# A change to a kernel

A Trainium2 kernel in raw Bass. Each change is traced through the code before it is run; then its result is given, and at the end why.

## The inputs

From the reference program:

~~~python
kernel_name = 'mk_hybrid_d1_jaxref_r4_74d2f4'
~~~

The reference program's inputs, by name, type and shape:

~~~text
L0_attn_a_X: float32 [16, 512, 256]
L0_attn_a_Wq: float32 [256, 1024]
L0_attn_a_Wk: float32 [256, 1024]
L0_attn_a_Wv: float32 [256, 1024]
L0_attn_a_Wpost: float32 [1024, 256]
L0_attn_b_wq_w: float32 [256, 256]
L0_attn_b_wq_b: float32 [256]
L0_attn_b_wk_w: float32 [256, 256]
L0_attn_b_wk_b: float32 [256]
L0_attn_b_wv_w: float32 [256, 256]
L0_attn_b_wv_b: float32 [256]
L0_attn_b_wo_w: float32 [256, 256]
L0_attn_b_wo_b: float32 [256]
L0_ffn_W1: float32 [1024, 256]
L0_ffn_b1: float32 [1024]
L0_ffn_W2: float32 [256, 1024]
L0_ffn_b2: float32 [256]
~~~

## The kernel

This version passes the check below. Parts that the changes do not touch are left out, as marked.

~~~python
import concourse.bass as bass
from concourse import mybir
from contextlib import ExitStack
def hybrid_block_kernel(nc, X, WQ, WK, WV, WPOST, WB, BQK, BV, WO, BO, W1T, B1, W2T, B2, COS, SIN, X1, OUT):
    F32, F32R = mybir.dt.float32, mybir.dt.float32r
    ALU = mybir.AluOpType
    ACT = mybir.ActivationFunctionType
    AX = mybir.AxisListType
    P = 128
    BATCH, S, D = X.shape
    TB = S // P
    KT = D // P
    DA = WQ.shape[1]
    H = 16
    HA = DA // H
    HB = D // H
    PAIRS = H // 2
    FF = W1T.shape[1]
    FT = FF // P
    QUADS = H // 4
    EPS = 1e-5
    SCALE_A = float(HA) ** -0.5
    SCALE_B = float(HB) ** -0.5
    UNITS = 2 * H
    HS = S // 2
    KB = 1024
    ctx = ExitStack()
    with ctx:
# ... lines 29 to 31 left out
        def at(name, kb, shape, dt=F32):
            size = 4
            for n in shape[1:]:
                size *= n
            arena_end[0] = max(arena_end[0], kb * KB + size)
            assert arena_end[0] <= 206 * KB
            return nc.alloc_sbuf_tensor_at(name, shape, dt, offset=ARENA + int(kb * KB))
        ident = at("ident", 0, [P, P])
        rstd = at("rstd", 0.5, [P, TB])
# ... lines 41 to 49 stand in the diff
        wa_hi = at("wa_hi", 2, [P, KT, 3 * DA], F32R)
        wa_lo = at("wa_lo", 26, [P, KT, 3 * DA], F32R)
        wpost_hi = at("wpost_hi", 50, [P, DA // P, D], F32R)
        wpost_lo = at("wpost_lo", 58, [P, DA // P, D], F32R)
# ... lines 54 to 69 stand in the diff
        wb_lo = at("wb_lo", 24, [P, KT, 3 * D], F32R)
        wo = at("wo", 30, [P, QUADS, D])
        cos = at("cos", 34, [P, S])
        sin = at("sin", 36, [P, S])
# ... lines 74 to 94 left out
        h_hi = at("h_hi", 154, [P, FT, S], F32R)
        h_lo = at("h_lo", 170, [P, FT, S], F32R)
        qk_flat = (at("q_flat", 154, [P, 2, S]), at("k_flat", 158, [P, 2, S]))
        rot = (at("q_rot", 162, [P, 4, S]), at("k_rot", 170, [P, 4, S]))
# ... lines 99 to 108 stand in the diff
        ps_t = ps("ps_t", [P, 2, S])
        ps_o = ps("ps_o", [P, S])
        ps_m = ps("ps_m", [P, S])
        banks = [ps_t[:, 0, :], ps_t[:, 1, :], ps_m[:, :]]
        def sem(name):
            return ctx.enter_context(nc.semaphore(name))
        weights_in = sem("weights_in")
        matrix_in = [sem(f"matrix_in{i}") for i in range(4)]
# ... lines 117 to 123 stand in the diff
        ones_set = sem("ones_set")
        dve_step = sem("dve_step")
        a_x_in = sem("a_x_in")
        x_in = sem("x_in")
        a_x_out = sem("a_x_out")
# ... lines 129 to 131 left out
        a_stats_ready = sem("a_stats_ready")
# ... lines 133 to 143 left out
        a_qk_done = sem("a_qk_done")
# ... lines 145 to 147 left out
        a_exp_done = sem("a_exp_done")
        exp_done = sem("exp_done")
        recip_ready = sem("recip_ready")
        e_normed = sem("e_normed")
        a_values_done = sem("a_values_done")
# ... lines 153 to 163 left out
        max_in = [sem(f"max_in{i}") for i in range(PAIRS)]
# ... lines 165 to 167 left out
        rope_step = sem("rope_step")
        turned = sem("turned")
# ... lines 170 to 176 stand in the diff
        def passes(xs_hi, xs_lo, hi, lo):
            for k in range(KT):
                yield k, xs_hi, hi
                yield k, xs_hi, lo
            for k in range(KT):
                yield k, xs_lo, hi
        def feature_major(out, xs_hi, xs_lo, hi, lo, c0):
            todo = list(passes(xs_hi, xs_lo, hi, lo))
            for i, (k, xs, w) in enumerate(todo):
                last = nc.tensor.matmul(out, w[:, k, c0:c0 + P], xs[:, k, :], start=(i == 0), stop=(i == len(todo) - 1))
            return last
        def token_major(out, xs_hi, xs_lo, hi, lo, t, c0, n):
            todo = list(passes(xs_hi, xs_lo, hi, lo))
            for i, (k, xs, w) in enumerate(todo):
                last = nc.tensor.matmul(out, xs[:, k, t * P:(t + 1) * P], w[:, k, c0:c0 + n],
                                        start=(i == 0), stop=(i == len(todo) - 1))
            return last
        def bank(fill):
            return banks[fill % 3]
        def wait_filled(engine, fill):
            engine.wait_ge(bank_filled[fill % 3], fill // 3 + 1)
        def wait_emptied(engine, fill):
            engine.wait_ge(bank_freed[fill % 3], fill // 3 + 1)
# ... lines 200 to 216 stand in the diff
        todo_of = {}
        for s in range(BATCH):
            for k in range(KT):
# ... lines 220 to 238 stand in the diff
                    for k in range(4):
                        if table[half][k] + late(s, half) == slot - UNITS * s:
                            yield PAIRS * s + 4 * half + k
# ... lines 242 to 272 left out
        steps_of, fill_of, fills = {}, {}, 0
        for slot in range(FIRST_A, LAST + SHIFT):
# ... lines 275 to 291 left out
        for _, part, s in norms:
# ... lines 293 to 298 left out
        def last_use(s, pair):
            return UNITS * s + 8 * (pair // 2) + 6 + pair % 2 + 1
# ... lines 301 to 337 stand in the diff
                    sp.dma_start(cos[:, :], COS).then_inc(weights_in, 16)
                    sp.dma_start(sin[:, :], SIN).then_inc(weights_in, 16)
                    for rows, src in ((bv_rows, BV), (bo_rows, BO)):
                        sp.dma_start(rows[:, :], src.to_broadcast([P, D])).then_inc(weights_in, 16)
                    sp.wait_ge(consts_set, 1)
                    for j in range(4):
                        sp.dma_start(wo[32 * j:32 * j + HB, :, :], WO[j]).then_inc(weights_in, 16)
                def load_ahead(s):
                    if s:
                        sp.wait_ge(x_saved, 16 * s)
                    else:
                        sp.wait_ge(a_x_out, 16)
                        sp.wait_ge(res_ready, BATCH)
# ... lines 351 to 382 left out
                def max_rows(s, pair):
                    wait_emptied(sp, fill_of["max", "attn", pair, s])
# ... lines 385 to 387 left out
                sp.dma_start(xa_of(0), X[0, :, :].rearrange("(t p) d -> p t d", p=P)).then_inc(a_x_in, 16)
                for i, w in enumerate((WQ, WK, WV)):
                    sp.dma_start(wa_raw[:, :, i * DA:(i + 1) * DA],
                                 w.rearrange("(k p) n -> p k n", p=P)).then_inc(raw_in[i], 16)
                sp.dma_start(wpost_raw[:, :, :], WPOST.rearrange("(k p) n -> p k n", p=P)).then_inc(raw_in[3], 16)
                for slot in range(FIRST_A, LAST + SHIFT):
                    if slot < LAST_A:
                        for s in range(BATCH):
# ... lines 396 to 411 stand in the diff
                            if r == -113:
                                load_ahead(s)
# ... lines 414 to 423 left out
                sp.wait_ge(x_out, 16 * BATCH)
            @block.gpsimd
# ... lines 426 to 433 stand in the diff
                        .then_inc(parts_ready, 1)
                def a_residual(s):
                    pool.wait_ge(a_xn_ready, TB * (s + 1))
                    nc.gpsimd.tensor_tensor(xa_of(s), xa_of(s), xn_a[:, :, :], ALU.add).then_inc(res_ready, 1)
                def a_inverse_deviation(s):
# ... lines 439 to 446 stand in the diff
                    nc.gpsimd.tensor_tensor(rstd[:, :], rstd[:, :], minus_half[:, :], ALU.pow).then_inc(rstd_ready, 1)
                def add_bias(part, s):
                    pool.wait_ge(xn_ready, TB * (nth_norm[part, s] + 1))
                    if part == "ffn0" and s == 0:
                        pool.wait_ge(weights_in, 11 * 16)
                    nc.gpsimd.tensor_tensor(x_of[part][:, :, :], x_of[part][:, :, :],
                                            rows_of(bo_rows if part == "attn" else b2_rows), ALU.add).then_inc(biased, 1)
# ... lines 454 to 457 left out
                def rotate(n, s):
                    i, piece = n // 3, n % 3
                    if piece < 2:
                        wait_emptied(pool, fill_of["qk", "attn", 2 * i + piece, s])
                        half = qk_flat[i][:, piece, :]
                        for m, table in ((0, (cos, sin)[piece]), (2, (sin, cos)[piece])):
                            nc.gpsimd.tensor_tensor(rot[i][:, m + piece, :], half, table[:, :], ALU.mult).then_inc(rope_step, 1)
# ... lines 465 to 469 left out
                nc.gpsimd.memset(ident[:, :], 0.0).then_inc(ident_set, 1)
                pool.wait_ge(ident_set, 2)
                nc.gpsimd.affine_select(out=ident[:, :], in_=ident[:, :], compare_op=ALU.not_equal, fill=1.0,
# ... lines 473 to 480 stand in the diff
                            r = slot - UNITS * s
                            if r == POWER:
# ... lines 483 to 490 stand in the diff
                                hidden_low(part, i, s)
                        for piece, part, s in norm_steps.get(step - 1, []):
                            if piece == 2:
                                inverse_deviation(part, s)
                        for s in range(BATCH):
# ... lines 496 to 500 left out
                                rotate(ROTATE.index(r), s)
            @block.tensor
# ... lines 503 to 520 stand in the diff
                        fill = fill_of["turn", part, u]
                        if fill >= 3:
                            wait_emptied(pe, fill - 3)
# ... lines 524 to 546 stand in the diff
                    fill = fill_of[todo]
                    if fill >= 3:
                        wait_emptied(pe, fill - 3)
                    if s == 0 and kind != "gamma":
                        if kind == "x":
                            pe.wait_ge(ident_set, 3)
                        else:
                            pe.wait_ge(wa_split, {"qk": SPLIT_OF_PAIR[a >= 2][b % 2], "v": 3, "post": 6}[kind])
                    if kind == "x":
                        pe.wait_ge(a_xn_ready, TB * (s + 1))
                        for t in range(TB):
                            last = nc.tensor.transpose(bank(fill)[:, t * P:(t + 1) * P], xn_a[:, t, a * P:(a + 1) * P], ident[:, :])
                    elif kind == "qk":
                        if a == 0 and b == 0:
                            for k in range(KT):
                                wait_emptied(pe, fill_of["x", k, 0, s])
                        last = feature_major(bank(fill), xh_a, xl_a, wa_hi, wa_lo, b * DA + a * P)
# ... lines 564 to 581 stand in the diff
                    if block_ == 0:
                        pe.wait_ge(b_stacked[pair], 8 * 16 * (s + 1))
# ... lines 584 to 587 left out
                    for h in range(2):
                        rows = slice(64 * h, 64 * h + 48)
                        last = mm(ps_s[:, score_bank(u) + h, :], q_stack[rows, pair, block_ * P:(block_ + 1) * P], k_stack[rows, pair, :],
                                  start=True, stop=True)
                    last.then_inc(qk_done, 1)
# ... lines 593 to 616 left out
                def product(kind, part, i, s, fill):
# ... lines 618 to 652 left out
                    elif kind == "v":
                        last = token_major(half, xh, xl, wb_hi, wb_lo, i, 2 * D, D)
                    elif kind == "max":
                        pe.wait_ge(max_done, UNITS * s + 4 * i + 4)
                        last = nc.tensor.transpose(bank(fill)[0:8, 0:P], max_b[:, i % 2, :, :].rearrange("p h t -> p (h t)"),
                                                   ident[:, :])
                    elif kind == "sum":
                        pe.wait_ge(copied, QUADS * s + i + 1)
                        for t in range(TB):
                            last = nc.tensor.transpose(bank(fill)[:, t * P:(t + 1) * P], weighted[:, i % 2, t * P:(t + 1) * P],
                                                       ident[:, :])
                    else:
                        pe.wait_ge(widened, QUADS * s + i + 1)
                        for t in range(TB):
                            last = nc.tensor.transpose(bank(fill)[:, t * P:(t + 1) * P],
                                                       recip_wide[:, t, :, :].rearrange("p h w -> p (h w)"), ident[:, :])
                    if kind not in ("wo", "down", "v") or i % 2 == 1:
# ... lines 670 to 681 stand in the diff
                    if 0 <= u < UNITS_ALL:
                        scores(u)
                    if 0 <= u - L < UNITS_ALL:
                        turned_scores(u - L)
                    if (u - L) % 2 == 0 and 0 <= (u - L) // 2 - 1 < UNITS_ALL // 2:
# ... lines 687 to 689 left out
                            product(*todo)
            @block.scalar
# ... lines 692 to 711 stand in the diff
                    if kind == "x":
                        wait_filled(act, fill)
                        nc.scalar.activation(xh_a[:, a, :], bank(fill), ACT.Copy).then_inc(a_xh_ready, 1)
                    elif kind == "qk":
# ... lines 716 to 728 stand in the diff
                    nc.scalar.activation(heads_a[:, n % 6, :], heads_a[:, n % 6, :], ACT.Gelu).then_inc(gelu_done, 1)
                def exps(v):
# ... lines 731 to 735 left out
                def copy_values(n):
                    act.wait_ge(values_done, 4 * n + 4)
                    if n == 0:
                        act.wait_ge(a_x_out, 16 * BATCH)
                    if n >= 2:
                        wait_emptied(act, fill_of["recip", "attn", (n - 2) % QUADS, (n - 2) // QUADS])
                    nc.scalar.activation(weighted[:, n % 2, :], ps_o[:, :], ACT.Copy).then_inc(copied, 1)
                def empty(kind, part, i, s, fill):
                    if kind == "transpose":
                        wait_filled(act, fill)
                        nc.scalar.activation(xh[:, i, :], bank(fill), ACT.Copy).then_inc(xh_ready, 1)
# ... lines 747 to 775 left out
                def widen(i, s, fill):
                    wait_emptied(act, fill)
                    if s or i:
                        wait_filled(act, fill_of["recip", "attn", (i - 1) % QUADS, s - (i == 0)])
                    src = recip_b[:, i % 2, :, :].rearrange("p t (h o) -> p t h o", o=1)
                    nc.scalar.activation(recip_wide[:, :, :, :], src.to_broadcast([P, TB, 4, 32]), ACT.Copy).then_inc(widened, 1)
                def parts_high(i, half, s):
# ... lines 783 to 785 left out
                    if s == 0 and i == 1:
                        act.wait_ge(first_turned, half + 1)
                    else:
                        act.wait_ge(turned, 4 * s + 2 * i + half + (-1 if s else 1))
                    turned_half = rot[i][:, 2 * half, :]
                    if i == 0:
                        nc.scalar.activation(roped_q[:, 0, half, :], turned_half, ACT.Copy).then_inc(high_ready, 1)
                    else:
                        both = turned_half.rearrange("p (o s) -> p o s", o=1).to_broadcast([P, 2, S])
                        nc.scalar.activation(roped_k[:, 0:2, half, :], both, ACT.Copy).then_inc(high_ready, 1)
                for slot in range(FIRST_A, LAST + SHIFT):
# ... lines 797 to 806 stand in the diff
                                    for n in range(PAIRS * s + 4 * half, PAIRS * s + 4 * half + 4):
                                        a_gelu(n)
# ... lines 809 to 827 left out
            def _(dve):
                steps = [0]
                def link(ins):
                    steps[0] += 1
                    ins.then_inc(dve_step, 1)
                    dve.wait_ge(dve_step, steps[0])
                def a_statistics(s, first):
                    dve.wait_ge(a_x_in, 16 * (s + 1))
                    for t in (first, first + 1):
# ... lines 837 to 847 stand in the diff
                    dve.wait_ge(a_stats_ready, 2 * s + 2)
                    for t in range(TB):
                        ins = nc.vector.bn_aggr(mean_var[:, t, :], stats[:, t, :])
                    link(ins)
                    nc.vector.tensor_scalar(rstd[:, :], mean_var[:, :, 1], EPS, None, ALU.add).then_inc(a_var_ready, 1)
                def a_normalise(s, first):
# ... lines 854 to 856 left out
                    for t in (first, first + 1):
                        nc.vector.tensor_scalar(xn_a[:, t, :], xa_of(s)[:, t, :], mean_var[:, t, 0:1], rstd[:, t:t + 1],
# ... lines 859 to 877 stand in the diff
                    if kind == "x":
                        dve.wait_ge(a_xh_ready, KT * s + a + 1)
                        emptied(nc.vector.tensor_tensor(xl_a[:, a, :], bank(fill), xh_a[:, a, :], ALU.subtract), fill)
                    elif kind == "qk":
                        n = PAIRS * s + a
                        dve.wait_ge(hi_ready, 2 * n + b + 1)
                        ins = nc.vector.scalar_tensor_tensor(raw_a[:, n % 2, 2 * b + 1, :], bank(fill), SCALE_A if b == 0 else 1.0,
                                                             raw_a[:, n % 2, 2 * b, :], ALU.mult, ALU.subtract)
                        emptied(ins, fill)
# ... lines 887 to 908 stand in the diff
                    if k == 0:
                        for m in range(KT):
                            ins = nc.vector.tensor_copy(wb_hi[:, m, :], wb_raw[m][:, :])
                        ins.then_inc(weights_split, 1)
# ... lines 913 to 916 left out
                def absolute_sum(i):
                    dve.wait_ge(matrix_in[i], 16)
                    raw = (w1_raw, w2_raw)[i]
                    nc.vector.tensor_reduce(abs_sum[:, i:i + 1], raw[:, :, :].rearrange("p k n -> p (k n)"), AX.X, ALU.add,
                                            apply_absolute_value=True).then_inc(abs_summed, 1)
                def thresholds():
                    fill = fill_of["gamma", 0, 0, 0]
                    wait_filled(dve, fill)
                    ins = nc.vector.tensor_scalar(gamma[:, :], bank(fill)[:, 0:2], 1.0 / (D * FF), EPS, ALU.mult, ALU.add)
# ... lines 926 to 929 left out
                def quantise(i):
                    raw, w = ((w1_raw, w1), (w2_raw, w2))[i]
                    flat, out = raw[:, :, :].rearrange("p k n -> p (k n)"), w[:, :, :].rearrange("p k n -> p (k n)")
                    link(nc.vector.tensor_scalar(out, flat, half_gamma[:, 1, i:i + 1], None, ALU.is_lt))
                    nc.vector.scalar_tensor_tensor(out, flat, half_gamma[:, 0, i:i + 1], out, ALU.is_gt, ALU.subtract)\
                        .then_inc(weights_ready, 1)
                def set_key_ones():
# ... lines 937 to 943 stand in the diff
                    nc.vector.tensor_scalar(bqk[:, 0:2], bqk_raw[:, 0:2], SCALE_B, None, ALU.mult)
                    nc.vector.tensor_copy(bqk[:, 2:4], bqk_raw[:, 2:4]).then_inc(weights_ready, 1)
                def statistics(part, s, t):
                    if part == "ffn0":
                        dve.wait_ge(x_in, 16 * (s + 1))
                    else:
                        kind, of = ("down", "ffn0") if part == "attn" else ("wo", "ffn1")
                        wait_emptied(dve, fill_of[kind, of, t, s])
                    for t in (t, t + 1):
                        ins = nc.vector.bn_stats(stats[:, t, :], x_of[part][:, t, :])
                    ins.then_inc(stats_ready, 1)
                def aggregate(part, s):
                    dve.wait_ge(stats_ready, 2 * nth_norm[part, s] + 2)
                    for t in range(TB):
                        ins = nc.vector.bn_aggr(mean_var[:, t, :], stats[:, t, :])
                    link(ins)
                    nc.vector.tensor_scalar(rstd[:, :], mean_var[:, :, 1], EPS, None, ALU.add).then_inc(var_ready, 1)
# ... lines 961 to 986 left out
                def empty(kind, part, i, s, fill):
# ... lines 988 to 1005 left out
                    elif kind == "sum":
                        wait_filled(dve, fill)
                        sums = bank(fill).rearrange("p (t h w) -> p t h w", h=4, w=32)[:, :, :, HB]
# ... lines 1009 to 1012 left out
                def empty_low(kind, part, i, s, fill):
                    if kind == "transpose":
                        dve.wait_ge(xh_ready, KT * nth_norm[part, s] + i + 1)
                        emptied(nc.vector.tensor_tensor(xl[:, i, :], bank(fill), xh[:, i, :], ALU.subtract), fill)
                    elif kind == "max":
                        dve.wait_ge(m_high, PAIRS * s + i + 1)
                        emptied(nc.vector.tensor_tensor(m_rows[0:8, i % 2, 1, :], bank(fill)[0:8, 0:P], m_rows[0:8, i % 2, 0, :],
# ... lines 1020 to 1035 stand in the diff
                            r = slot - UNITS * s
                            if r in STATS:
                                a_statistics(s, 2 * STATS.index(r))
                            if r == AGGREGATE:
# ... lines 1040 to 1086 left out
    half, tokens = 8, 512
# ... lines 1088 to 1113 left out
~~~

## The check

Each version is built for the chip and then run in the instruction-level simulator with its race detector on. The run must end, and the outputs must be finite and agree with the reference within bounds. A version can fail by a data race, a semaphore race, a deadlock, NaN or inf, wrong values, a read of memory that it has not written, or a refusal by the build. The simulator fills memory that was never written with NaN and refuses most reads of bytes that still belong to an earlier tile. The race detector takes semaphore waits and drains, with what follows from them, as order. Queue order serves between TensorE's matmuls and transposes, except in the row-tile case below; on another engine it does not order a compute instruction's write after an earlier compute instruction's read, whatever the distance. It also counts as data races, when nothing orders them, two engines on one PSUM bank and 32-partition quadrant, reads included; two matmuls from different row tiles of one tiling mode into one bank and quadrant; and two Pool instructions in which different Q7 cores both read or both write the same 16 partitions, the cores being counted from each operand's start partition. A wait on an engine's compute instruction covers its earlier compute instructions. Most reads of SBUF or PSUM bytes last written under another tensor's name are refused, padding included.

## Change 1, to the kernel above

~~~diff
--- before.py
+++ after.py
@@ -41,9 +41,9 @@
         minus_half = at("minus_half", 0.53125, [P, TB])
         stats = at("stats", 0.5625, [P, TB, 6])
         mean_var = at("mean_var", 0.6875, [P, TB, 2])
-        neg_max = at("neg_max", 0.75, [P, 4, 2])
-        sums = at("sums", 0.8125, [P, 4, 2])
-        recip = at("recip", 0.875, [P, 4, 2])
+        neg_max = at("neg_max", 0.75, [P, 5, 2])
+        sums = at("sums", 0.8125, [P, 5, 2])
+        recip = at("recip", 0.875, [P, 5, 2])
         abs_sum = at("abs_sum", 1.25, [P, 2])
         gamma = at("gamma", 1.28125, [P, 2])
         half_gamma = at("half_gamma", 1.3125, [P, 2, 2])
@@ -54,16 +54,15 @@
         xh_a = at("xh_a", 66, [P, KT, S], F32R)
         xl_a = at("xl_a", 70, [P, KT, S], F32R)
         xn_a = at("xn_a", 74, [P, TB, D])
-        x_a = at("x_a", 78, [P, 2, TB, D])
+        x_a = [at("x_a0", 78, [P, TB, D]), at("x_a1", 82, [P, TB, D]), at("x_a2", 146, [P, TB, D])]
         v_a = at("v_a", 86, [P, TB, DA])
         heads_a = at("heads_a", 102, [P, 6, S])
         heads_parts = at("heads_parts", 114, [P, 4, 2, S], F32R)
-        stack_a = at("stack_a", 130, [P, 2, 2, 3, S], F32R)
         raw_a = at("raw_a", 154, [P, 2, 4, S], F32R)
-        et_a = at("et_a", 170, [P, 5, TB, HS])
-        e_a = at("e_a", 190, [P, 4, 2, S])
+        et_a = at("et_a", 170, [P, 4, TB, 2, P])
+        e_a = at("e_a", 186, [P, 5, 2, S])
         wa_raw = at("wa_raw", 102, [P, KT, 3 * DA])
-        wpost_raw = at("wpost_raw", 170, [P, DA // P, D])
+        wpost_raw = at("wpost_raw", 138, [P, DA // P, D])
         w1 = at("w1", 2, [P, KT, FF], F32R)
         w2 = at("w2", 10, [P, FT, D], F32R)
         wb_hi = at("wb_hi", 18, [P, KT, 3 * D], F32R)
@@ -99,10 +98,10 @@
         max_b = at("max_b", 1.375, [P, 2, 2, TB])
         recip_b = at("recip_b", 1.5, [P, 2, TB, 4])
         recip_wide = at("recip_wide", 204, [P, TB, 4, 32])
-        w1_raw = at("w1_raw", 154, [P, KT, FF])
-        w2_raw = at("w2_raw", 162, [P, FT, D])
-        wb_raw = [at("wb_raw0", 130, [P, 3 * D]), at("wb_raw1", 133, [P, 3 * D])]
-        ones = at("ones", 49, [P, P])
+        w1_raw = at("w1_raw", 130, [P, KT, FF])
+        w2_raw = at("w2_raw", 138, [P, FT, D])
+        wb_raw = [at("wb_raw0", 150.5, [P, 3 * D]), at("wb_raw1", 146, [P, 3 * D])]
+        ones = at("ones", 150, [P, P])
         def ps(name, shape):
             return ctx.enter_context(nc.psum_tensor(name, shape, F32))
         ps_s = ps("ps_s", [P, 4, S])
@@ -117,7 +116,9 @@
         consts_set = sem("consts_set")
         raw_in = [sem(f"raw_in{i}") for i in range(4)]
         ident_set = sem("ident_set")
+        wa_cast = sem("wa_cast")
         wa_split = sem("wa_split")
+        gamma_ones = sem("gamma_ones")
         abs_summed = sem("abs_summed")
         weights_split = sem("weights_split")
         weights_ready = sem("weights_ready")
@@ -170,7 +171,6 @@
         first_turned = sem("first_turned")
         high_ready = sem("high_ready")
         roped = sem("roped")
-        stacked = [sem("stacked0"), sem("stacked1")]
         b_stacked = [sem(f"b_stacked{i}") for i in range(PAIRS)]
         def rows_of(tile):
             return tile[:, :].rearrange("p (o d) -> p o d", o=1).to_broadcast([P, TB, D])
@@ -200,17 +200,19 @@
         def emptied(ins, fill):
             ins.then_inc(bank_freed[fill % 3], 1)
         UNITS_ALL = BATCH * UNITS
-        XT, QK_FIRST, VALUE_SLOTS = -10, -8, ((-6, -5, -2, -1), (3, 3, 7, 15))
-        POST = ((27, 31), (42, 43))
-        STATS, AGGREGATE, POWER, NORMALISE = (-17, -16), -15, -15, (-13, -12)
-        RESIDUAL, LOAD_X, SAVE_X, STACK_FIRST = 13, -20, 44, -6
-        GELUS = (19, 35)
-        HEADS_HIGH, HEADS_LOW = ((20, 20, 21, 21), (36, 36, 37, 37)), ((20, 21, 22, 23), (36, 37, 38, 39))
-        FIRST_A, LAST_A, LATE = -21, UNITS_ALL + 18, 4
-        LAST_QK, LAST_POST = ("qk", PAIRS - 1, 1, BATCH - 1), ("post", 1, 1, BATCH - 1)
-        LOAD_W1, LOAD_W2, LOAD_WB, SPLIT, ABS = 500, 503, 506, (511, 512), (503, 506)
-        GAMMA, QUANTISE, SCALE, CLEAR = 508, (509, 510), 514, (513, 514)
-        FIRST_SPLIT, SPLIT_OF_PAIR = (-12, -9, -6, -5, -4, -3), ((1, 2), (4, 5))
+        XT, QK_SLOTS = -9, (-7, -6)
+        FIRST_VALUES, VALUE_SLOTS = (-5, -4, -1, 0), ((-8, -5, -4, -1), (7, 8, 15, 16))
+        POST, LAST_POSTS = ((32, 32, 35, 36), (43, 44, 51, 52)), (45, 46, 47, 48)
+        STATS, AGGREGATE, POWER, NORMALISE = (-16, -15), -14, -14, (-12, -11)
+        RESIDUAL, LOAD_X, SAVE_X, LAST_SAVE = 13, -22, 54, 50
+        GELUS, BOTH_TURNED = (19, 35), (4, 20)
+        HEADS_HIGH, HEADS_LOW = ((21, 21, 22, 22), (37, 37, 38, 38)), ((22, 22, 23, 24), (38, 38, 39, 40))
+        LEAD = 4
+        FIRST_A, LAST_A, LATE = -21, UNITS_ALL + 20, 4
+        LAST_QK = ("qk", PAIRS - 1, 1, BATCH - 1)
+        LOAD_W, LOAD_WB, LOAD_REST, SPLIT, ABS = 40, 484, 503, (508, 509), (471, 473)
+        GAMMA, QUANTISE, SCALE, CLEAR = 474, (504, 506), 514, (513, 514)
+        FIRST_CAST, FIRST_SPLIT, SPLIT_OF_PAIR = (None, None, -8, -5, -4, 5), (-11, -8, -7, -4, -2, 6), ((1, 2), (4, 5))
         SHIFT = 554
         def late(s, half):
             return LATE if (s, half) == (BATCH - 1, 1) else 0
@@ -220,19 +222,22 @@
                 todo_of.setdefault(UNITS * s + XT, []).append(("x", k, 0, s))
             for p in range(PAIRS):
                 for i in range(2):
-                    todo_of.setdefault(UNITS * s + QK_FIRST + 4 * p + i, []).append(("qk", p, i, s))
+                    todo_of.setdefault(UNITS * s + QK_SLOTS[i] + 4 * p, []).append(("qk", p, i, s))
             for g in range(2):
                 for tok in range(TB):
-                    todo_of.setdefault(UNITS * s + VALUE_SLOTS[g][tok], []).append(("v", g, tok, s))
+                    todo_of.setdefault(UNITS * s + (FIRST_VALUES if s == g == 0 else VALUE_SLOTS[g])[tok], []).append(("v", g, tok, s))
             for half in range(2):
-                for two in range(2):
-                    todo_of.setdefault(UNITS * s + POST[half][two] + late(s, half), []).append(("post", half, two, s))
+                for tok in range(TB):
+                    where = LAST_POSTS if late(s, half) else POST[half]
+                    todo_of.setdefault(UNITS * s + where[tok], []).append(("post", half, tok, s))
         todo_of.setdefault(GAMMA, []).append(("gamma", 0, 0, 0))
         value_copy = (("act", "dve", "act", "dve"), ("dve", "dve", "act", "dve"))
+        first_columns = ((0, slice(0, S // 2)), (1, slice(DA, DA + S // 2)), (2, slice(2 * DA, 3 * DA)),
+                         (0, slice(S // 2, DA)), (1, slice(DA + S // 2, 2 * DA)), (3, slice(0, D)))
         def parts_of(n):
             return heads_parts[:, n % 4, :, :]
         def xa_of(s):
-            return x_a[:, s % 2, :, :]
+            return x_a[(s + 1) % 3][:, :, :]
         def pairs_at(table, slot):
             for s in range(BATCH):
                 for half in range(2):
@@ -301,37 +306,24 @@
         with nc.Block() as block:
             @block.sync
             def _(sp):
-                def a_stack(n):
-                    for i in range(2):
-                        wait_emptied(sp, fill_of["qk", n % PAIRS, i, n // PAIRS])
-                    if n >= 2:
-                        sp.wait_ge(a_qk_done, 4 * (n - 1))
-                    raw = raw_a[:, n % 2, :, :].bitcast(F32)
-                    for h in range(2):
-                        src = slice(HA * h, HA * (h + 1))
-                        dst = stack_a[:, n % 2, h, :, :].bitcast(F32)
-                        sp.dma_start(dst[0:HA, 0, :], raw[src, 0, :]).then_inc(stacked[n % 2], 16)
-                        sp.dma_start(dst[0:HA, 1:3, :], raw[src, 2:4, :]).then_inc(stacked[n % 2], 16)
-                        sp.dma_start(dst[HA:P, :, :], raw[src, 1:4, :]).then_inc(stacked[n % 2], 16)
                 def a_load_x(s):
-                    if s >= 2:
-                        sp.wait_ge(a_x_out, 16 * (s - 1))
+                    if s >= 3:
+                        sp.wait_ge(a_x_out, 16 * (s - 2))
                     sp.dma_start(xa_of(s), X[s, :, :].rearrange("(t p) d -> p t d", p=P)).then_inc(a_x_in, 16)
                 def a_save_x(s):
-                    for two in range(2):
-                        wait_emptied(sp, fill_of["post", 1, two, s])
+                    for tok in range(TB):
+                        wait_emptied(sp, fill_of["post", 1, tok, s])
                     sp.dma_start(X1[s, :, :].rearrange("(t p) d -> p t d", p=P), xa_of(s)).then_inc(a_x_out, 16)
-                def load_w1():
-                    sp.wait_ge(stacked[0], PAIRS * BATCH // 2 * 6 * 16)
+                def load_w():
                     sp.dma_start(w1_raw[:, :, :], W1T.rearrange("(k p) n -> p k n", p=P)).then_inc(matrix_in[0], 16)
+                    sp.wait_ge(wa_split, 6)
+                    sp.dma_start(w2_raw[:, :, :], W2T.rearrange("(k p) n -> p k n", p=P)).then_inc(matrix_in[1], 16)
                 def load_wb():
-                    sp.wait_ge(a_qk_done, UNITS_ALL - 4)
+                    sp.wait_ge(a_x_out, 16 * (BATCH - 2))
                     for k in range(KT):
                         sp.dma_start(wb_raw[k][:, :], WB[k * P:(k + 1) * P, :]).then_inc(matrix_in[2], 16)
-                def load_w2_and_rows():
+                def load_rest():
                     wait_filled(sp, fill_of[LAST_QK])
-                    sp.wait_ge(stacked[1], PAIRS * BATCH // 2 * 6 * 16)
-                    sp.dma_start(w2_raw[:, :, :], W2T.rearrange("(k p) n -> p k n", p=P)).then_inc(matrix_in[1], 16)
                     sp.dma_start(bqk_raw[:, :], BQK).then_inc(weights_in, 16)
                     sp.dma_start(b1[:, :], B1).then_inc(weights_in, 16)
                     sp.dma_start(b2_rows[:, :], B2.to_broadcast([P, D])).then_inc(weights_in, 16)
@@ -396,16 +388,14 @@
                             r = slot - UNITS * s
                             if r == LOAD_X and s:
                                 a_load_x(s)
-                            if (r - STACK_FIRST) % 4 == 0 and 0 <= (r - STACK_FIRST) // 4 < PAIRS:
-                                a_stack(PAIRS * s + (r - STACK_FIRST) // 4)
-                            if r == SAVE_X + late(s, 1):
+                            if r == (SAVE_X if s < BATCH - 1 else LAST_SAVE):
                                 a_save_x(s)
-                    if slot == LOAD_W1:
-                        load_w1()
+                    if slot == LOAD_W:
+                        load_w()
                     if slot == LOAD_WB:
                         load_wb()
-                    if slot == LOAD_W2:
-                        load_w2_and_rows()
+                    if slot == LOAD_REST:
+                        load_rest()
                     for step in (2 * (slot - SHIFT), 2 * (slot - SHIFT) + 1):
                         for s in range(BATCH):
                             r = step - SLOT * s
@@ -426,8 +416,8 @@
             def _(pool):
                 def a_normalise_exps(u):
                     pool.wait_ge(recip_ready, u + 1)
-                    factor = recip[:, u % 4, :].rearrange("p (j o) -> p j o", o=1).to_broadcast([P, 2, S])
-                    nc.gpsimd.tensor_tensor(e_a[:, u % 4, :, :], e_a[:, u % 4, :, :], factor, ALU.mult).then_inc(e_normed, 1)
+                    factor = recip[:, u % 5, :].rearrange("p (j o) -> p j o", o=1).to_broadcast([P, 2, S])
+                    nc.gpsimd.tensor_tensor(e_a[:, u % 5, :, :], e_a[:, u % 5, :, :], factor, ALU.mult).then_inc(e_normed, 1)
                 def a_heads_low(n):
                     pool.wait_ge(heads_high, n + 1)
                     nc.gpsimd.tensor_tensor(parts_of(n)[:, 1, :], heads_a[:, n % 6, :], parts_of(n)[:, 0, :], ALU.subtract)\
@@ -439,8 +429,9 @@
                     pool.wait_ge(a_var_ready, s + 1)
                     nc.gpsimd.tensor_tensor(rstd[:, :], rstd[:, :], minus_half[:, :], ALU.pow).then_inc(a_rstd_ready, 1)
                 def set_gamma_ones():
+                    nc.gpsimd.memset(ones[:, :], 1.0).then_inc(gamma_ones, 1)
+                def clear_wo():
                     wait_filled(pool, fill_of[LAST_QK])
-                    nc.gpsimd.memset(ones[:, :], 1.0)
                     nc.gpsimd.memset(wo[:, :, :], 0.0).then_inc(consts_set, 1)
                 def inverse_deviation(part, s):
                     pool.wait_ge(var_ready, nth_norm[part, s] + 1)
@@ -473,8 +464,8 @@
                                         base=0, pattern=[[-1, P]], channel_multiplier=1).then_inc(ident_set, 1)
                 for slot in range(FIRST_A, LAST + SHIFT):
                     if slot < LAST_A:
-                        if 0 <= slot + 2 < UNITS_ALL:
-                            a_normalise_exps(slot + 2)
+                        if 0 <= slot + LEAD - 1 < UNITS_ALL:
+                            a_normalise_exps(slot + LEAD - 1)
                         for n in pairs_at(HEADS_LOW, slot):
                             a_heads_low(n)
                         for s in range(BATCH):
@@ -483,8 +474,10 @@
                                 a_inverse_deviation(s)
                             if r == RESIDUAL:
                                 a_residual(s)
-                    if slot == LOAD_W2:
+                    if slot == LOAD_W:
                         set_gamma_ones()
+                    if slot == LOAD_REST:
+                        clear_wo()
                     for step in (2 * (slot - SHIFT), 2 * (slot - SHIFT) + 1):
                         for kind, part, i, s, fill in steps_of.get(step - 3, []):
                             if kind == "up":
@@ -503,18 +496,21 @@
             def _(pe):
                 mm = nc.tensor.matmul
                 def a_scores(u):
-                    n, half, h = u // 4, u // 2 % 2, u % 2
+                    n = u // 4
                     if u % 4 == 0:
-                        pe.wait_ge(stacked[n % 2], (n // 2 + 1) * 6 * 16)
-                    if u >= 2:
-                        pe.wait_ge(a_exp_done, u - 1)
-                    st = stack_a[:, n % 2, h, :, :]
+                        for i in range(2):
+                            wait_emptied(pe, fill_of["qk", n % PAIRS, i, n // PAIRS])
+                    if u:
+                        pe.wait_ge(a_exp_done, u)
+                    raw = raw_a[:, n % 2, :, :]
                     for j in range(2):
-                        c = (2 * half + j) * P
-                        out = ps_s[:, 2 * (u % 2) + j, :]
-                        mm(out, st[:, 0, c:c + P], st[:, 1, :], start=True, stop=False)
-                        last = mm(out, st[:, 0, c:c + P], st[:, 2, :], start=False, stop=True)
-                    last.then_inc(a_qk_done, 1)
+                        c = (u % 4 + j) * P
+                        for m, (q_part, k_part) in enumerate(((0, 2), (0, 3), (1, 2))):
+                            for h in range(2):
+                                rows = slice(HA * h, HA * (h + 1))
+                                last = mm(ps_s[:, 2 * j + h, :], raw[rows, q_part, c:c + P], raw[rows, k_part, :],
+                                          start=(m == 0), stop=(m == 2))
+                        last.then_inc(a_qk_done, 1)
                 def a_transposes(u):
                     pe.wait_ge(e_normed, u + 1)
                     for part in range(2):
@@ -524,23 +520,25 @@
                         for t in (2 * part, 2 * part + 1):
                             for j in range(2):
                                 c = (t % 2) * HS + j * P
-                                last = nc.tensor.transpose(bank(fill)[:, c:c + P], e_a[:, u % 4, j, t * P:(t + 1) * P], ident[:, :])
+                                last = nc.tensor.transpose(bank(fill)[:, c:c + P], e_a[:, u % 5, j, t * P:(t + 1) * P], ident[:, :])
                         last.then_inc(bank_filled[fill % 3], 1)
-                def a_values(n):
+                def a_values(q):
+                    n, half = q // 2, q % 2
                     s, p = n // PAIRS, n % PAIRS
-                    for part in range(2):
-                        wait_emptied(pe, fill_of["turn", part, 4 * n + 3])
-                    if n:
+                    for u in (2 * q, 2 * q + 1):
+                        for part in range(2):
+                            wait_emptied(pe, fill_of["turn", part, u])
+                    if n and half == 0:
                         pe.wait_ge(a_copied, n)
-                    if p % 4 == 0:
+                    if p % 4 == 0 and half == 0:
                         for tok in range(TB):
                             wait_emptied(pe, fill_of["v", p // 4, tok, s])
-                    for half in range(2):
-                        for t in range(TB):
-                            for h in range(2):
-                                c = (2 * p + h) * HA
-                                last = mm(ps_o[HA * h:HA * (h + 1), half * HS:(half + 1) * HS], v_a[:, t, c:c + HA],
-                                          et_a[:, (4 * n + 2 * half + h) % 5, t, :], start=(t == 0), stop=(t == TB - 1))
+                    for t in range(TB):
+                        for h in range(2):
+                            c = (2 * p + h) * HA
+                            out = ps_o[HA * h:HA * (h + 1), half * HS:(half + 1) * HS].rearrange("p (b q) -> p b q", b=2)
+                            last = mm(out, v_a[:, t, c:c + HA], et_a[:, 2 * (q % 2):2 * (q % 2) + 2, t, h, :],
+                                      start=(t == 0), stop=(t == TB - 1))
                     last.then_inc(a_values_done, 1)
                 def a_product(todo):
                     kind, a, b, s = todo
@@ -564,18 +562,17 @@
                     elif kind == "v":
                         last = token_major(bank(fill), xh_a, xl_a, wa_hi, wa_lo, b, 2 * DA + a * S, S)
                     elif kind == "gamma":
-                        pe.wait_ge(consts_set, 1)
+                        pe.wait_ge(gamma_ones, 1)
                         pe.wait_ge(abs_summed, 2)
                         last = mm(bank(fill)[:, 0:2], ones[:, :], abs_sum[:, :], start=True, stop=True)
                     else:
                         pe.wait_ge(parts_ready, PAIRS * s + 4 * a + 4)
-                        for t in (2 * b, 2 * b + 1):
-                            for k in range(4):
-                                p = 4 * a + k
-                                parts = parts_of(PAIRS * s + p)
-                                for m, (part, w) in enumerate(((0, wpost_hi), (0, wpost_lo), (1, wpost_hi))):
-                                    last = mm(bank(fill)[:, (t % 2) * D:(t % 2 + 1) * D], parts[:, part, t * P:(t + 1) * P],
-                                              w[:, p, :], start=(k == 0 and m == 0), stop=(k == 3 and m == 2))
+                        for k in range(4):
+                            p = 4 * a + k
+                            parts = parts_of(PAIRS * s + p)
+                            for m, (part, w) in enumerate(((0, wpost_hi), (0, wpost_lo), (1, wpost_hi))):
+                                last = mm(bank(fill)[:, 0:D], parts[:, part, b * P:(b + 1) * P], w[:, p, :],
+                                          start=(k == 0 and m == 0), stop=(k == 3 and m == 2))
                     last.then_inc(bank_filled[fill % 3], 1)
                 def scores(u):
                     s, pair, block_ = u // UNITS, u % UNITS // 4, u % 4
@@ -670,12 +667,14 @@
                         last.then_inc(bank_filled[fill % 3], 1)
                 for slot in range(FIRST_A, LAST + SHIFT):
                     if slot < LAST_A:
-                        if 0 <= slot + 3 < UNITS_ALL:
-                            a_scores(slot + 3)
+                        if slot % 2 == 0 and 0 <= slot + LEAD < UNITS_ALL:
+                            a_scores(slot + LEAD)
+                        if slot % 2 == 1 and 3 <= slot < UNITS_ALL:
+                            a_values((slot - 3) // 2)
+                        if slot == UNITS_ALL:
+                            a_values(UNITS_ALL // 2 - 1)
                         if 0 <= slot < UNITS_ALL:
                             a_transposes(slot)
-                        if slot % 4 == 0 and 1 <= slot // 4 <= PAIRS * BATCH:
-                            a_values(slot // 4 - 1)
                         for todo in todo_of.get(slot, []):
                             a_product(todo)
                     u = slot - SHIFT
@@ -692,20 +691,21 @@
             def _(act):
                 def a_exps(u):
                     act.wait_ge(a_max_done, u + 1)
-                    if u >= 4:
-                        wait_filled(act, fill_of["turn", 1, u - 4])
-                    for j in range(2):
-                        ins = nc.scalar.activation(e_a[:, u % 4, j, :], ps_s[:, 2 * (u % 2) + j, :], ACT.Exp,
-                                                   bias=neg_max[:, u % 4, j:j + 1], accum_out=sums[:, u % 4, j:j + 1])
+                    if u >= 5:
+                        wait_filled(act, fill_of["turn", 1, u - 5])
+                    for h in range(2):
+                        ins = nc.scalar.activation(e_a[:, u % 5, h, :], ps_s[:, 2 * (u % 2) + h, :], ACT.Exp,
+                                                   bias=neg_max[:, u % 5, h:h + 1], accum_out=sums[:, u % 5, h:h + 1])
                     ins.then_inc(a_exp_done, 1)
                 def a_copy_turned(u):
                     fill = fill_of["turn", 1, u]
                     wait_filled(act, fill)
-                    if u == 0:
-                        act.wait_ge(wa_split, 6)
-                    if u >= 5:
-                        act.wait_ge(a_values_done, (u - 5) // 4 + 1)
-                    emptied(nc.scalar.activation(et_a[:, u % 5, 2:4, :].rearrange("p t s -> p (t s)"), bank(fill), ACT.Copy), fill)
+                    emptied(nc.scalar.activation(et_a[:, u % 4, 2:4, :, :].rearrange("p t h q -> p (t h q)"), bank(fill), ACT.Copy), fill)
+                def cast_first_weights(n):
+                    i, columns = first_columns[n]
+                    raw, high = ((wa_raw, wa_hi), (wpost_raw, wpost_hi))[i == 3]
+                    act.wait_ge(raw_in[i], 16)
+                    nc.scalar.activation(high[:, :, columns], raw[:, :, columns], ACT.Copy).then_inc(wa_cast, 1)
                 def a_high(todo):
                     kind, a, b, s = todo
                     fill = fill_of[todo]
@@ -716,13 +716,13 @@
                         n = PAIRS * s + a
                         wait_filled(act, fill)
                         if b == 0 and n >= 2:
-                            act.wait_ge(stacked[n % 2], n // 2 * 6 * 16)
+                            act.wait_ge(a_qk_done, 4 * (n - 1))
                         nc.scalar.activation(raw_a[:, n % 2, 2 * b, :], bank(fill), ACT.Copy, scale=SCALE_A if b == 0 else 1.0)\
                             .then_inc(hi_ready, 1)
                     elif kind == "v" and value_copy[a][b] == "act":
                         wait_filled(act, fill)
                         if s:
-                            act.wait_ge(a_values_done, PAIRS * (s - 1) + 4 * a + 4)
+                            act.wait_ge(a_values_done, 2 * (PAIRS * (s - 1) + 4 * a + 4))
                         emptied(nc.scalar.activation(v_a[:, b, a * S:(a + 1) * S], bank(fill), ACT.Copy), fill)
                 def a_gelu(n):
                     act.wait_ge(a_copied, n + 1)
@@ -797,10 +797,13 @@
                     if slot < LAST_A:
                         for todo in todo_of.get(slot - 1, []):
                             a_high(todo)
-                        if 0 <= slot < UNITS_ALL:
+                        if 0 <= slot < UNITS_ALL and slot % UNITS not in BOTH_TURNED:
                             a_copy_turned(slot)
-                        if 0 <= slot + 3 < UNITS_ALL:
-                            a_exps(slot + 3)
+                        if 0 <= slot + LEAD < UNITS_ALL:
+                            a_exps(slot + LEAD)
+                        for n in range(2, 6):
+                            if slot == FIRST_CAST[n]:
+                                cast_first_weights(n)
                         for s in range(BATCH):
                             for half in range(2):
                                 if slot - UNITS * s == GELUS[half] + late(s, half):
@@ -837,11 +840,13 @@
                         ins = nc.vector.bn_stats(stats[:, t, :], xa_of(s)[:, t, :])
                     ins.then_inc(a_stats_ready, 1)
                 def split_first_weights(n):
-                    i, columns = ((0, slice(0, S // 2)), (1, slice(DA, DA + S // 2)), (2, slice(2 * DA, 3 * DA)),
-                                  (0, slice(S // 2, DA)), (1, slice(DA + S // 2, 2 * DA)), (3, slice(0, D)))[n]
+                    i, columns = first_columns[n]
                     raw, high, low = ((wa_raw, wa_hi, wa_lo), (wpost_raw, wpost_hi, wpost_lo))[i == 3]
-                    dve.wait_ge(raw_in[i], 16)
-                    link(nc.vector.tensor_copy(high[:, :, columns], raw[:, :, columns]))
+                    if n < 2:
+                        dve.wait_ge(raw_in[i], 16)
+                        link(nc.vector.tensor_copy(high[:, :, columns], raw[:, :, columns]))
+                    else:
+                        dve.wait_ge(wa_cast, n - 1)
                     nc.vector.tensor_tensor(low[:, :, columns], raw[:, :, columns], high[:, :, columns], ALU.subtract)\
                         .then_inc(wa_split, 1)
                 def a_aggregate(s):
@@ -859,19 +864,19 @@
                                                 ALU.subtract, ALU.mult).then_inc(a_xn_ready, 1)
                 def a_unit_max(u):
                     dve.wait_ge(a_qk_done, u + 1)
-                    nc.vector.reduce_max(neg_max[:, u % 4, :], ps_s[:, 2 * (u % 2):2 * (u % 2) + 2, :], AX.X, negate=True)\
+                    nc.vector.reduce_max(neg_max[:, u % 5, :], ps_s[:, 2 * (u % 2):2 * (u % 2) + 2, :], AX.X, negate=True)\
                         .then_inc(a_max_done, 1)
                 def a_invert(u):
                     dve.wait_ge(a_exp_done, u + 1)
-                    if u >= 4:
-                        dve.wait_ge(e_normed, u - 3)
-                    nc.vector.reciprocal(recip[:, u % 4, :], sums[:, u % 4, :]).then_inc(recip_ready, 1)
+                    if u >= 5:
+                        dve.wait_ge(e_normed, u - 4)
+                    nc.vector.reciprocal(recip[:, u % 5, :], sums[:, u % 5, :]).then_inc(recip_ready, 1)
                 def a_copy_turned(u):
-                    fill = fill_of["turn", 0, u]
-                    wait_filled(dve, fill)
-                    if u >= 5:
-                        dve.wait_ge(a_values_done, (u - 5) // 4 + 1)
-                    emptied(nc.vector.tensor_copy(et_a[:, u % 5, 0:2, :].rearrange("p t s -> p (t s)"), bank(fill)), fill)
+                    for part in range(2 if u % UNITS in BOTH_TURNED else 1):
+                        fill = fill_of["turn", part, u]
+                        wait_filled(dve, fill)
+                        out = et_a[:, u % 4, 2 * part:2 * part + 2, :, :].rearrange("p t h q -> p (t h q)")
+                        emptied(nc.vector.tensor_copy(out, bank(fill)), fill)
                 def a_low(todo):
                     kind, a, b, s = todo
                     fill = fill_of[todo]
@@ -887,22 +892,22 @@
                     elif kind == "v" and value_copy[a][b] == "dve":
                         wait_filled(dve, fill)
                         if s:
-                            dve.wait_ge(a_values_done, PAIRS * (s - 1) + 4 * a + 4)
+                            dve.wait_ge(a_values_done, 2 * (PAIRS * (s - 1) + 4 * a + 4))
                         emptied(nc.vector.tensor_copy(v_a[:, b, a * S:(a + 1) * S], bank(fill)), fill)
                     elif kind == "post":
                         wait_filled(dve, fill)
                         dve.wait_ge(res_ready, s + 1)
-                        x = xa_of(s)[:, 2 * b:2 * b + 2, :]
-                        emptied(nc.vector.tensor_tensor(x, x, bank(fill).rearrange("p (t d) -> p t d", d=D), ALU.add), fill)
+                        x = xa_of(s)[:, b, :]
+                        emptied(nc.vector.tensor_tensor(x, x, bank(fill)[:, 0:D], ALU.add), fill)
                 def a_copy_values(n):
-                    dve.wait_ge(a_values_done, n + 1)
+                    dve.wait_ge(a_values_done, 2 * n + 2)
                     if n >= 6:
                         dve.wait_ge(parts_ready, n - 5)
                     nc.vector.tensor_copy(heads_a[:, n % 6, :], ps_o[:, :]).then_inc(a_copied, 1)
                 def a_heads_to_high(n):
                     dve.wait_ge(gelu_done, n + 1)
                     if n >= 4:
-                        wait_filled(dve, fill_of["post", (n - 4) % PAIRS // 4, 1, (n - 4) // PAIRS])
+                        wait_filled(dve, fill_of["post", (n - 4) % PAIRS // 4, TB - 1, (n - 4) // PAIRS])
                     nc.vector.tensor_copy(parts_of(n)[:, 0, :], heads_a[:, n % 6, :]).then_inc(heads_high, 1)
                 def split_wb(k):
                     dve.wait_ge(matrix_in[2], 16 * KT)
@@ -937,7 +942,7 @@
                     dve.wait_ge(a_qk_done, UNITS_ALL)
                     nc.vector.memset(k_stack[:, :, :].bitcast(F32), 1.0).then_inc(ones_set, 1)
                 def set_value_ones():
-                    dve.wait_ge(a_values_done, PAIRS * BATCH)
+                    dve.wait_ge(a_values_done, 2 * PAIRS * BATCH)
                     nc.vector.memset(v_b[:, :, :, :, HB:32], 1.0).then_inc(ones_set, 1)
                 def scale_biases():
                     dve.wait_ge(weights_in, 11 * 16)
@@ -1020,16 +1025,16 @@
                                                         ALU.subtract), fill)
                 for slot in range(FIRST_A, LAST + SHIFT):
                     if slot < LAST_A:
-                        if 0 <= slot + 2 < UNITS_ALL:
-                            a_invert(slot + 2)
+                        if 0 <= slot + LEAD - 1 < UNITS_ALL:
+                            a_invert(slot + LEAD - 1)
                         for todo in todo_of.get(slot - 1, []):
                             a_low(todo)
-                        if 0 <= slot + 3 < UNITS_ALL:
-                            a_unit_max(slot + 3)
+                        if 0 <= slot + LEAD < UNITS_ALL:
+                            a_unit_max(slot + LEAD)
                         if 0 <= slot < UNITS_ALL:
                             a_copy_turned(slot)
-                        if (slot - 1) % 4 == 0 and 1 <= (slot - 1) // 4 <= PAIRS * BATCH:
-                            a_copy_values((slot - 1) // 4 - 1)
+                        if slot % 4 == 2 and 6 <= slot < 4 * PAIRS * BATCH + 6:
+                            a_copy_values((slot - 6) // 4)
                         for n in pairs_at(HEADS_HIGH, slot):
                             a_heads_to_high(n)
                         for s in range(BATCH):
~~~

### Trace

1. The diff in order:
 - neg_max, sums and recip go from 4 to 5 slots.
 - x_a becomes three buffers at 78, 82 and 146 KiB. stack_a and its DMAs go. et_a becomes [P,4,TB,2,P] at 170, and e_a five slots at 186. wpost_raw, w1_raw, w2_raw, wb_raw and ones move.
 - Semaphores wa_cast and gamma_ones are added, stacked is removed, and the slot tables are new.
 - SP: a_stack is gone, load and save waits change, and load_w and load_rest are new.
 - Pool: slots go mod 5, and ones is split from wo.
 - PE: a_scores reads raw_a by row halves, a_values runs per two units, and post runs per token tile.
 - ACT and DVE: et_a waits are dropped, casts are shared, and a_values_done thresholds double.

2. Space. The shapes give D=256, KT=2, S=512, DA=1024, HA=64, BATCH=16 and UNITS_ALL=512. raw_a takes 2·4·2048=16384 B, 154–170. et_a takes 4·4·2·128·4=16384 B, 170–186. e_a takes 5·2·2048=20480 B, 186–206. Its end is exactly 206·1024=210944, and the assert uses `<=`. wpost_raw is 138–146, x_a2 146–150, ones 150–150.5, wb_raw0 150.5–153.5, wb_raw1 146–149. neg_max needs 40 B in a 64 B pitch. All of it fits.

3. Does a_scores put two row tiles into one bank? `rows = slice(HA * h, ...)` gives rows 0–63 and 64–127, and the output is `ps_s[:, 2 * j + h, :]`. Head 0 always writes banks 0 and 2, head 1 banks 1 and 3. The Trainium skill's PSUM page forbids different row tiles in the same bank at the same time. Each bank also holds one open group, with start at m=0 and stop at m=2. Closed.

4. Score banks against their readers. At u=0, slot -4, there is no exp wait and a_qk_done reaches 1, then 2. At u=2, slot -2, the wait is `a_exp_done >= 2`, so exps 0 and 1 have read all four banks, and each exp waited on its max. At u=510, slot 506, the wait is 510. DVE reads banks 0,1 only after the first increment, while PE fills 2,3. exps(u-1) stands at ACT slot u-5, so PE is not held for ever.

5. raw_a. Pair n is produced at slots 4n-7 and 4n-6 and split one slot later. Scores(4n) at slot 4n-4 wait for both banks emptied; DVE's low part waited on hi_ready, so ACT's high part is covered too. Overwrite: pair n waits `4*(n-1)`. For n=2 that is 4, which are the four units of pair 0. For n=127 it is 504, all units of pair 125. The low write follows hi_ready. Products (0,2), (0,3), (1,2) are hi·hi, hi·lo, lo·hi.

6. et_a has lost its a_values_done wait. Can copy_turned(u) overwrite bytes still being read? a_values(q) runs at PE slot 2q+3 and reads buffers of units 2q and 2q+1. Unit 2q+4 is transposed at slot 2q+4, later on PE. The copy waits for that bank's filled count, and matmuls complete in program order by the Trainium skill's TensorE page. q=0: slot 3 before u=4. q=100: slot 203 before u=204. q=253 at slot 509 precedes u=510. q=254 goes at 511, q=255 at 512, with no later writer. The dropped wait is implied.

7. Values layout. Transposes put unit u, tile t, head j at `(t % 2) * HS + j * P`, which matches (t h q). The moving operand [P,2,128] matches output (b q), 256 columns. Heads write partitions 0–63 and 64–127, separate quadrants. The second half starts after the first half's group has closed, and clearing bits leaves data. a_copy_values(n) waits 2n+2 at slot 4n+6: n=0 waits 2, n=127 waits 256 at slot 514. PE's half 0 of the next pair waits on a_copied.

8. e_a, sums, recip, neg_max mod 5. exps(u) waits turn 1 of u-5, which was after e_normed u-4, hence after the reciprocal. recip waits e_normed u-4. neg_max(u) follows DVE's wait in invert(u-1) on exp u-1, later than exp u-5. Closed.

9. Value products at -8 now precede the qk product at -7, and only qk waits for the x banks. Can v read xl_a unwritten? Take s=1: at slot 23 the fills are turns f, f+1 and x f+2, f+3. At slot 24 the turns are f+4 and f+5, and v is f+6. The exact numbering lines are left out; PE's issue order implies this one. Turn 1 waits fill f+2, v waits f+3: both x banks emptied, by the instructions that write xl_a after a_xh_ready. For s=0, FIRST_VALUES starts at -5, after qk. The implied order holds. Old reads of xh_a end at slot 22, before the x transposes.

10. v_a. Group 0 of s=1 copies from slot 25, waiting 8; a_values(7) was at slot 17. Group 1 waits 16 at slot 40; a_values(15) was at slot 33. First uses, slots 3 and 19, wait for emptied.

11. First weights. Casts 2–5 raise wa_cast to 1–4, and DVE waits n-1 before reading high. Split 2 at -7 follows cast -8, and split 5 at 6 follows cast 5. PE's wa_split wait covers ACT's bytes through DVE. heads_a over wa_raw: the first write waits a_values_done 2, PE having waited wa_split 5 at slot 2. w2_raw over wpost_raw waits wa_split 6.

12. x buffers. s=0,1,2 use 82, 146, 78. Load s at 32s-22 waits 16(s-2), and only saves 0..s-3 were issued by then, at 32s-42 the latest, so no other in-flight save can supply the count. load_wb at 484 waits 224; save 13 was at 470 and save 14 is at 502. x_a2's last user is s=13. wb_raw1 is safe.

13. Post. Parts for the late half arrive at slot 44 of s=15, LAST_POSTS are 45–48, DVE adds by 49 and the save is at 50, slot 530 of 532. Heads_high at 37 waits for the post at 36, and at 53 for the one at 52. heads_a[0] at slot 30 waits parts_ready 1, from slot 22.

14. Handover. gamma_ones replaces consts_set for ones, written once at slot 40. Quantise at 504 follows DVE's last qk empty at 503, so writing w1 over wa_hi is ordered. wo is cleared after LAST_QK filled. Key ones at 513 follow the post bank of slot 512, whose fill waited on DVE work after the splits. Tensors in lines 74 to 94 are left out.

15. No fault was found. The riskiest new access is the et_a overwrite without its own wait, closed by `wait_filled(act, fill)` and the DVE counterpart, with a_values ahead of a_transposes on PE. The forecast is a pass.

Verdict before the run: it passes the check (chance of passing: 82 in 100).

### Result

The version failed with a semaphore race.

~~~text
SemaphoreRace: DVE (I-41547) waits for semaphore $119 a_x_in >= 16, which can be met by SP (I-123) (incremented it to 16) and also by SP (I-128) (incremented it to 32): on hardware the wait may pass after either.
~~~

## Trying a fix

The DVE wait `a_x_in >= 16` in `a_statistics(0, ...)` counts SP's load 0 (I-123, to 16); SP's I-128 (to 32) is load 1, ordered after neither that wait nor load 0's completion. Before the change, `a_stack` waits on SP stood before load 1 at slot 12. They are gone; load 1 at slot 10 has no wait, and `if s >= 3` leaves load 2 at slot 42 open in the same way. From s=3 on, the save of s-3 waits for post banks that DVE empties after its statistics of s-1, so `a_x_out` supplies the order. The repair must order loads 1 and 2 after the preceding increment. A wait on `a_x_in` in `a_load_x` cures both and needs no work from another engine.

~~~diff
--- before.py
+++ after.py
@@ -308,4 +308,5 @@
             def _(sp):
                 def a_load_x(s):
+                    sp.wait_ge(a_x_in, 16 * s)
                     if s >= 3:
                         sp.wait_ge(a_x_out, 16 * (s - 2))
~~~

Load s is now issued only after the full 16 * s has arrived, so its increment follows every increment that the DVE waits for 16 * s count. SP's own wait precedes load s, so it cannot race either. The awaited loads are already issued and depend on nothing later, so no deadlock arises, and no space changes. The remaining risk is a second fault that this early one hid, above all in the handover to the left-out second block, where the stack waits also vanished. Chance of passing: 68 in 100.

The patched version passed the check.

The run confirms that both early loads are now ordered; the patched version was not run on a chip. The patch cures the fault: each load is issued only after the previous one has landed. The forecast's "must order loads 1 and 2 after the preceding increment" was too strict: ordering each of them after the DVE's wait for the preceding count would also be safe. It gives up having loads 0 and 1, or 1 and 2, in flight together. From s=3 on the line adds nothing. A semaphore for each x buffer would be another place to mend. The handover risk in the forecast did not show.

## Why change 1 failed

When the increments are those of DMAs, as here, one that a wait does not count is safe only when it is ordered after that wait or after the increments that the wait counted. The Trainium skill's DMA page gives the reason: the engines of a DMA finish independently, so two DMAs in flight on one semaphore can let a wait pass before the first has landed. A chip could therefore take statistics of partly loaded x; that harm was not run for this kernel. Before the change, `wait_emptied(sp, ...)` in `a_stack`, from slot -6, followed DVE's statistics of s=0.

The trace in hindsight. Step 12 went wrong: "Load s at 32s-22 waits 16(s-2), and only saves 0..s-3 were issued by then". It asked whether the count of `a_x_out` was sound and whether the buffers were free. It never asked who else can meet the wait on `a_x_in`, and it passed over s=1 and s=2, for which `if s >= 3` gives no wait.

Step 1 noted that `a_stack` and its DMAs go, but no step listed the order its waits gave to later SP instructions. Writing out SP's stream up to slot 10 would have shown load 0, four weight loads and load 1 with no wait between them. At slot 40 the wait `wa_split` 6 stands before load 2, but it follows neither load 1's completion nor DVE's wait for 32.

To carry over. When a block of waits is removed from a queue that issues DMAs, list the later DMAs it held back. For each that shares a semaphore with an earlier DMA, where some wait counts the earlier one without it, find the wait that keeps it from being issued before the earlier DMA has landed or its count has been consumed, starting with the first trips that a guard such as `if s >= 3` exempts.
